# A change to a kernel

A Trainium2 kernel in raw Bass. Each change is traced through the code before it is run; then its result is given, and at the end why.

## The inputs

From the reference program:

~~~python
kernel_name = 'mk_conv_preact_d4_conv_nchw1024_r4_d56de8'
~~~

The reference program's inputs, by name, type and shape:

~~~text
x: float32 [8, 256, 16, 16]
L0_conv_conv_w: float32 [256, 281]
L0_conv_conv_b: float32 [256]
L1_conv_w_qkv: float32 [24, 8]
L1_conv_b_qkv: float32 [24]
L2_conv_W: float32 [256, 256]
L2_conv_gamma: float32 [1]
L3_conv_gate_w: float32 [8, 256]
L3_conv_w1: float32 [8, 256, 256]
L3_conv_w2: float32 [8, 256, 256]
L3_conv_w3: float32 [8, 256, 256]
~~~

## The kernel

This version passes the check below. Parts that the changes do not touch are left out, as marked.

~~~python
import concourse.bass as bass
from concourse import mybir
from contextlib import ExitStack
def conv_stack_kernel(nc, x, conv_wT, conv_cT, conv_b, qkv_blocks, qk_bias, v_bias, gram_wT, gamma,
                      gate_wT, w13T, w2T, identity, ones, group_ones, edge_mask, expert_rank,
                      before, tables,
                      out):
    fp32, bf16 = mybir.dt.float32, mybir.dt.bfloat16
    ALU, ACT, AX = mybir.AluOpType, mybir.ActivationFunctionType, mybir.AxisListType.X
    AXY = mybir.AxisListType.XY
    B, C, SIDE = x.shape[0], x.shape[1], x.shape[2]
    N = SIDE * SIDE
    P = 128
    H = C // P
    T = B * N
    TILES = T // P
    CH = 512
    NCH = T // CH
    BPC = CH // N
    GROUP = 8
    K = 5
# ... lines 22 to 25 left out
    HEADS, D = 32, C // 32
    PARTS = 3
    KR = PARTS * PARTS * D
    HPG = 4
# ... lines 30 to 38 left out
    E = gate_wT.shape[1]
    TOP = 2
    PAIRS = TOP * TILES
    SLOTS = (TOP * T + E * (P - 1)) // P
    YROWS = T + P
    YR = 4
# ... lines 45 to 47 left out
    gram_dram = nc.dram_tensor("gram_rows", (TILES, P, ROW), fp32, kind="Internal").ap()
    part_dram = nc.dram_tensor("qk_parts", (2, C, PARTS, T), bf16, kind="Internal").ap()
    row_dram = nc.dram_tensor("token_rows", (YROWS, C + E), fp32, kind="Internal").ap()
    y_dram = nc.dram_tensor("pair_rows", (TOP * T + SLOTS * P, C), fp32, kind="Internal").ap()
    ctx = ExitStack()
    with ctx:
        def sb(name, shape, dt=fp32):
            return ctx.enter_context(nc.sbuf_tensor(name, shape, dt))
        def sem(name):
            return ctx.enter_context(nc.semaphore(name))
        def view(t, off, dims, rows=P):
            width = 1
            for s in t.shape[1:]:
                width *= s
            return bass.AP(t, off, [[width, rows]] + [list(d) for d in dims])
        x_res = sb("x_res", [P, H, T])
        x_hat = sb("x_hat", [P, H, T])
        work = sb("work", [P, H * T])
        e_ring = sb("e_ring", [P, ER, UW])
        scratch = sb("scratch", [P, 6144])
        q_stack = sb("q_stack", [KR, HPG, T], bf16)
        k_stack = sb("k_stack", [KR, HPG, T], bf16)
        v_slot = sb("v_slot", [P, B * H, HPG, HPG * D])
        w13_sb = sb("w13_sb", [P, H, E * 2 * C])
        w2_sb = sb("w2_sb", [P, H, E * C])
        conv_wT_sb = sb("conv_wT_sb", [P, H, C])
# ... lines 74 to 80 stand in the diff
        gate_sb = sb("gate_sb", [P, H, E])
        ident = sb("ident", [P, P])
        ident_neg = sb("ident_neg", [P, P], bf16)
        ones_sb = sb("ones_sb", [P, P])
# ... lines 85 to 96 left out
        SPC = H * BPC
        stats = sb("stats", [P, NCH, SPC, 6])
        gn = sb("gn", [P, NCH, 4, SPC])
        gn_tmp = sb("gn_tmp", [P, NCH, SPC])
        m_bf = sb("m_bf", [P, 2, P], bf16)
        ps = ctx.enter_context(nc.psum_tensor("ps", [P, 8, CH], fp32))
        TPC = CH // P
# ... lines 104 to 115 left out
        rest = e_ring[:, 0:2, :].rearrange("p a (s c) -> p (a s) c", s=2)
# ... lines 117 to 131 left out
        y_back = [buf.rearrange("p (t c) -> p t c", t=TILES) for buf in (work[:, :], x_hat[:, :].rearrange("p h t -> p (h t)"))]
        COL = 11 * TILES * E
        POS, HI, LO = (COL + 128 + i * PAIRS for i in range(3))
# ... lines 135 to 139 left out
        GATE = EMPTY + SLOTS
        OWN_GATE = GATE + SLOTS
        AWAY = OWN_GATE + E
        HALF = TILES // 2
# ... lines 144 to 153 stand in the diff
        def bank(i):
            return ps[:, i, :]
        def s_view(off, *dims):
            return view(scratch, off, dims)
        x_in = [sem(f"x_in{c}") for c in range(NCH)]
        first_in, conv_in, consts_in, w_in = sem("first_in"), sem("conv_in"), sem("consts_in"), sem("w_in")
        pool_init = sem("pool_init")
        gn_sums = [sem(f"gn_sums{k}") for k in range(4)]
# ... lines 162 to 168 stand in the diff
        parts_out = [sem(f"parts_out{n}") for n in range(2 * H)]
        cor_done, cor_tr, cor_t_done, y_done, relu_done, x1_done = (
            sem(n) for n in ("cor_done", "cor_tr", "cor_t_done", "y_done", "relu_done", "x1_done"))
        qk_done, part1, rest_done, part2, part3 = (
            sem(n) for n in ("qk_done", "part1", "rest_done", "part2", "part3"))
        v_done, v_stored = sem("v_done"), sem("v_stored")
        stack_in = [sem(f"stack_in{i}") for i in range(HPG)]
        scores_done, max_done, sub_done, exp_done, sum_done, ln_done = (
            sem(n) for n in ("scores_done", "max_done", "sub_done", "exp_done", "sum_done", "ln_done"))
        r_done, norm_done, pv_done = (sem(n) for n in ("r_done", "norm_done", "pv_done"))
        v_slot_ready = [sem(f"v_slot_ready{i}") for i in range(HPG)]
        acc_out, acc_tr, x2_added = (sem(n) for n in ("acc_out", "acc_tr", "x2_added"))
        tr2_done, xt_done, cx_done, cx_out, xx_done, xx_out, o_done, x3_done, xsum_done = (
            sem(n) for n in ("tr2_done", "xt_done", "cx_done", "cx_out", "xx_done", "xx_out", "o_done", "x3_done",
                             "xsum_done"))
        logits_done, logits_read, shifted, gate_exp, comb_done, gate_own, gate_done = (
            sem(n) for n in ("logits_done", "logits_read", "shifted", "gate_exp", "comb_done", "gate_own", "gate_done"))
        h_done, gelu_done, gated_done, gtr_done, gt_done, ye_done, ye_out = (
            sem(n) for n in ("h_done", "gelu_done", "gated_done", "gtr_done", "gt_done", "ye_done", "ye_out"))
        rtr_done, row_done, row_out, zero_out = sem("rtr_done"), sem("row_done"), sem("row_out"), sem("zero_out")
# ... lines 189 to 192 left out
        y_out = [sem(f"y_out{i}") for i in range(YR)]
        y_sum = sem("y_sum")
        xtr_done, xt_out = sem("xtr_done"), sem("xt_out")
        y_in = [sem(f"y_in{b}") for b in range(B)]
# ... lines 197 to 213 left out
        def score_banks(v):
            return ps[:, 2 * (v % SLOT):2 * (v % SLOT) + 2, :]
        def quarter(q):
            return slice((q % 2) * TILES + (q // 2) * HALF, (q % 2) * TILES + (q // 2 + 1) * HALF)
        def later_than(U, k):
# ... lines 219 to 225 stand in the diff
                for h in range(H):
                    sp.dma_start(x_res[:, h, c * CH:(c + 1) * CH].rearrange("p (b n) -> p b n", b=BPC),
                                 x[c * BPC:(c + 1) * BPC, h * P:(h + 1) * P].rearrange("b p y x -> p b (y x)")
                                 ).then_inc(x_in[c], 16)
                if c == 0:
# ... lines 231 to 242 stand in the diff
            for c in range(NCH):
                sp.wait_ge(gram_row, TPC * (c + 1))
                sp.dma_start(gram_dram[c * TPC:(c + 1) * TPC].rearrange("t p r -> p t r"),
                             view(scratch, GST + (c % 2) * TPC * ROW, [[ROW, TPC], [1, ROW]])
                             ).then_inc(gram_out[c], 16)
                sp.wait_ge(gram_out[c], 16)
                skew = bass.AP(gram_dram.tensor, c * TPC * P * ROW, [[ROW + 1, P], [P * ROW, TPC], [1, WIN]])
                sp.dma_start(view(scratch, BAND + c * TPC * WIN, [[WIN, TPC], [1, WIN]]), skew
                             ).then_inc(band_in[c], 16)
# ... lines 252 to 277 stand in the diff
                sp.wait_ge(scores_done, 4 * (i + 1))
                load_stack(1, i)
            for g in range(1, NG - 1):
                for i in range(HPG):
                    sp.wait_ge(scores_done, g * UPG + 4 * (i + 1))
                    load_stack(g + 1, i)
                    sp.dma_start(*weights[(g - 1) * HPG + i]).then_inc(w_in, 16)
            assert (NG - 2) * HPG == len(weights)
            for c in range(NCH):
                sp.wait_ge(row_done, BPC * (c + 1))
                sp.dma_start(row_dram[c * CH:(c + 1) * CH, 0:C].rearrange("(t p) c -> p t c", p=P),
                             rows[:, c * TPC:(c + 1) * TPC]).then_inc(row_out, 16)
            sp.wait_ge(comb_done, 1)
            sp.dma_start(row_dram[0:T, C:C + E].rearrange("(t p) e -> p t e", p=P),
                         s_view(7 * TILES * E, [E, TILES], [1, E])).then_inc(row_out, 16)
# ... lines 293 to 302 stand in the diff
                             x_res[:, :, b * N:(b + 1) * N]).then_inc(out_done, 16)
            sp.wait_ge(out_done, 16 * B)
        @block.gpsimd
        def _(pool):
# ... lines 307 to 312 stand in the diff
                                        parts[s // 2][:, s % 2, 1, c * CH:(c + 1) * CH], ALU.subtract).then_inc(part3, 1)
            def weights(U, u):
                pool.wait_ge(r_done, U + 1)
# ... lines 316 to 321 left out
            for b in range(B):
                pool.wait_ge(xhat_act, B * 2 + b + 1)
                pool.wait_ge(xhat_dve, B * 2 + b + 1)
                nc.gpsimd.tensor_tensor(x_res[:, :, b * N:(b + 1) * N], x_res[:, :, b * N:(b + 1) * N],
                                        x_hat[:, :, b * N:(b + 1) * N], ALU.add).then_inc(xsum_done, 1)
            for q in range(4):
                pool.wait_ge(hi_hot, q + 1)
                js = quarter(q)
                nc.gpsimd.tensor_tensor(hot_hi[:, 0, js], hot_hi[:, 2, js], view(tab, TILE0 + js.start, [[1, HALF], [0, SLOTS]]),
                                        ALU.mult).then_inc(hi_tiled, 1)
# ... lines 332 to 353 left out
        def _(act):
# ... lines 355 to 364 left out
            def deviation(k, c, n=1):
                act.wait_ge(gn_var, gn_calls(k, c))
                power(gn[:, c:c + n, 2], gn[:, c:c + n, 1], gn_rstd)
            def normalise(k, c):
                act.wait_ge(gn_coef, gn_calls(k, c))
                for i in range(BPC):
                    cols = slice((c * BPC + i) * N, (c * BPC + i + 1) * N)
                    nc.scalar.activation(x_hat[:, 0, cols], x_res[:, 0, cols], ACT.Identity,
                                         bias=gn[:, c, 3, i:i + 1], scale=gn[:, c, 2, i:i + 1]).then_inc(xhat_act, 1)
# ... lines 374 to 376 left out
            def squares_of(c):
                act.wait_ge(xhat_act, BPC * (c + 1))
                act.wait_ge(xhat_dve, BPC * (c + 1))
                nc.scalar.activation(view(work, c * CH, [[T, H], [1, CH]]), x_hat[:, :, c * CH:(c + 1) * CH],
                                     ACT.Square).then_inc(sq_done, 1)
            def inverse_norms(c):
                act.wait_ge(n2_floor, c + 1)
                power(rnorm[c], rnorm[c], rn_done)
            def conv_out(d):
                if d == 0:
                    act.wait_ge(conv_in, 16 * CONV)
                for o in range(H):
                    act.wait_ge(y_done, H * d + o + 1)
                    if d >= 1:
                        act.wait_ge(x1_done, d)
                    nc.scalar.activation(view(scratch, YB + o * CH, [[1, CH]]), bank(CONV_BANK[d % 2][o]), ACT.Relu,
                                         bias=conv_b_sb[:, o:o + 1]).then_inc(relu_done, 1)
            def first_part(n):
                s, c = QK_TILES[n]
                act.wait_ge(qk_done, n + 1)
# ... lines 397 to 403 stand in the diff
                nc.scalar.activation(parts[s // 2][:, s % 2, 1, c * CH:(c + 1) * CH], rest[:, n % 4], ACT.Copy).then_inc(part2, 1)
            def qk_tile(n):
                first_part(n)
                if n >= 1:
                    second_part(n - 1)
            deviation(0, 0)
            normalise(0, 0)
# ... lines 411 to 442 stand in the diff
            nc.scalar.activation(ones_bf[:], ones_sb[:], ACT.Copy).then_inc(act_chain, 1)
            chain[0] += 2
            def fill_v(g, i):
                nc.scalar.activation(view(v_slot, i * (HPG * D + D), [[HPG * HPG * D, B * H], [1, D]]),
                                     view(work, g * (HPG * D) + i * D, [[C, B * H], [1, D]]),
                                     ACT.Copy).then_inc(v_slot_ready[i], 1)
            def exponentials(U, v, u):
                act.wait_ge(sub_done, U + 1)
                if later_than(U, ER):
# ... lines 452 to 458 stand in the diff
                nc.scalar.activation(s_ln[:, u % 2], s_sum[:, u % 2], ACT.Ln).then_inc(ln_done, 1)
            def inverse(U, u):
                act.wait_ge(ln_done, U + 1)
# ... lines 462 to 464 left out
            def evacuate(g):
                act.wait_ge(pv_done, g * UPG)
                nc.scalar.activation(o_sb, bank(6), ACT.Copy).then_inc(acc_out, 1)
            def attention_step(U, v, u, g, has):
# ... lines 469 to 475 left out
                if u in (0, 1, 2, LAG) and has(u + 1) and has(0):
                    i = min(u, HPG - 1)
                    act.wait_ge(pv_done, g * UPG - 4 * (HPG - 1 - i))
# ... lines 479 to 522 left out
            def slot_step(s, r, body):
                if body(s):
# ... lines 525 to 527 left out
                    nc.scalar.activation(x_turned[:, r % 2], ps[:, 2 + r % 2, 0:C], ACT.Copy).then_inc(xt_out, 1)
                if body(s - 1):
# ... lines 530 to 532 left out
                    nc.scalar.activation(gelu1[:, (r + 1) % 2], ps[:, (r + 1) % 2, 0:C], ACT.Gelu).then_inc(gelu_done, 1)
                if body(s - 2):
                    act.wait_ge(gtr_done, s - 1)
                    if not isinstance(s, int) or s >= 4:
# ... lines 537 to 542 stand in the diff
            def count(ins):
                chain[0] += 1
                ins.then_inc(dve_chain, 1)
# ... lines 546 to 549 left out
            def statistics(k, c):
                for h in range(H):
                    for i in range(BPC):
                        b = c * BPC + i
                        count(nc.vector.bn_stats(stats[:, c, h * BPC + i], x_res[:, h, b * N:(b + 1) * N]))
                dve.wait_ge(dve_chain, chain[0])
                square, mean, scaled = (view(stats, c * SPC * 6 + i, [[6, SPC], [3, 2]]) for i in range(3))
                link(nc.vector.tensor_tensor(square, mean, mean, ALU.mult))
                nc.vector.scalar_tensor_tensor(out=square, in0=scaled, scalar=2.0 / N, in1=square, op0=ALU.mult,
                                               op1=ALU.add).then_inc(gn_sums[k], 1)
            def variance(k, c, n=1):
                dve.wait_ge(gn_group, gn_calls(k, c))
                pg = view(ps, GN_BANK[k] * CH, [[2 * SPC, n], [2, SPC], [1, 2]])
                mean, var, tmp = gn[:, c:c + n, 0], gn[:, c:c + n, 1], gn_tmp[:, 0:n]
                link(nc.vector.tensor_copy(mean, pg[:, :, :, 1]))
# ... lines 565 to 571 stand in the diff
                link(nc.vector.scalar_tensor_tensor(out=tmp, in0=rstd, scalar=-0.5, in1=rstd, op0=ALU.mult, op1=ALU.mult))
                link(nc.vector.tensor_tensor(tmp, tmp, var, ALU.mult))
                link(nc.vector.scalar_tensor_tensor(out=rstd, in0=tmp, scalar=1.5, in1=rstd, op0=ALU.add, op1=ALU.mult))
# ... lines 575 to 595 stand in the diff
                    q0 = (t // 2) * N + (P - REACH if hb else 0)
                    nc.vector.tensor_tensor(view(scratch, off, [[1, ROW - REACH]]), ps[:, 2 + i % 2, 0:ROW - REACH],
                                            rnorm[c][:, q0:q0 + ROW - REACH], ALU.mult).then_inc(gram_row, 1)
            def turned_correlations(d):
                dve.wait_ge(cor_tr, d + 1)
                nc.vector.tensor_tensor(cor_t[:, d * CH:(d + 1) * CH], ps[0:NK, 0, :], rnorm[d][0:NK], ALU.mult
                                        ).then_inc(cor_t_done, 1)
            def correlations(d):
                dve.wait_ge(band_in[d], 16)
                if d == 0:
                    dve.wait_ge(conv_in, 16 * CONV)
                nc.vector.tensor_tensor(view(scratch, COR + d * TPC * NK, [[NK, TPC], [K, K], [1, K]]),
                                        view(scratch, BAND + d * TPC * WIN, [[WIN, TPC], [1, K], [SIDE, K]]),
                                        view(mask_sb, 0, [[0, TPC], [1, K], [0, K]]), ALU.mult).then_inc(cor_done, 1)
            def add_conv(d):
                dve.wait_ge(relu_done, H * (d + 1))
                xr = x_res[:, :, d * CH:(d + 1) * CH]
                nc.vector.tensor_tensor(xr, xr, view(scratch, YB, [[CH, H], [1, CH]]), ALU.add).then_inc(x1_done, 1)
                dve.wait_ge(x1_done, d + 1)
            def qk_tile(n):
                s, c = QK_TILES[n]
                dve.wait_ge(part1, n + 1)
                if n == 3:
# ... lines 619 to 631 stand in the diff
            second_half(0, 0)
            for c in range(1, NCH):
                dve.wait_ge(x_in[c], 16 * H)
# ... lines 635 to 673 stand in the diff
            def maximum(U, v, u):
                dve.wait_ge(scores_done, U + 1)
                if later_than(U, 2):
# ... lines 677 to 679 left out
            def total(U, u):
# ... lines 681 to 683 left out
                nc.vector.tensor_reduce(s_sum[:, u % 2], by_position(e_ring[:, u % ER, :]), AXY, ALU.add).then_inc(sum_done, 1)
            def add_heads(g, group):
                dve.wait_ge(acc_tr, group)
                xr = view(x_res, g * (HPG * D) - HPG * D, [[T, H], [N, B], [1, HPG * D]])
                nc.vector.tensor_tensor(xr, xr, view(ps, 7 * CH, [[N, H], [HPG * D, B], [1, HPG * D]]),
                                        ALU.add).then_inc(x2_added, 1)
# ... lines 690 to 703 left out
            def choose(c, chunks, call, last=False):
                tiles = chunks * TPC
# ... lines 706 to 825 left out
            pos, hi = (s_view(o, [1, PAIRS]) for o in (POS, HI))
# ... lines 827 to 853 left out
            def slot_step(s, r, body):
# ... lines 855 to 869 left out
                if body(s - 3):
                    dve.wait_ge(ye_done, s - 2)
                    if not isinstance(s, int) or s >= 7:
                        dve.wait_ge(y_out[(r + 1) % YR], (s - r) * (16 // YR) + 16 * ((r - 3) // YR))
                    nc.vector.tensor_scalar(y_rows[:, (r + 1) % YR], ps[:, 6 + (r + 1) % 2, 0:C],
                                            view(scratch, (s - 3) + GATE, [[1, 1]]), None, ALU.mult).then_inc(ye_out, 1)
            slot_steps(dve, slot_step)
            for i in range(B + 1):
                if i < B:
                    dve.wait_ge(y_in[i], 16 * TOP)
                    nc.vector.tensor_tensor(y_back[0][:, H * i:H * (i + 1)], y_back[0][:, H * i:H * (i + 1)],
                                            y_back[1][:, H * i:H * (i + 1)], ALU.add).then_inc(y_sum, 1)
# ... lines 882 to 887 left out
        @block.tensor
        def _(pe):
            def group_norm(k, c, n=1):
# ... lines 891 to 898 stand in the diff
                last.then_inc(gn_group, 1)
            def normed(k, b):
                pe.wait_ge(xhat_act, B * k + b + 1)
# ... lines 902 to 915 stand in the diff
                    i, hb = c * TPC + t, t % 2
                    if i >= 2:
                        pe.wait_ge(gram_row, i - 1)
                    q0 = (i // 2) * N + (P - REACH if hb else 0)
                    for h in range(H):
                        last = nc.tensor.matmul(ps[:, 2 + i % 2, 0:ROW - REACH], x_hat[:, h, i * P:(i + 1) * P],
                                                x_hat[:, h, q0:q0 + ROW - REACH], start=(h == 0), stop=(h == H - 1))
                    last.then_inc(gram_done, 1)
            def conv_features(d, o):
                if d == 0:
                    pe.wait_ge(conv_in, 16 * CONV)
                normed(0, BPC * (d + 1) - 1)
                if d >= 2:
                    pe.wait_ge(relu_done, H * (d - 2) + o + 1)
                for h in range(H):
                    nc.tensor.matmul(bank(CONV_BANK[d % 2][o]), conv_wT_sb[:, h, o * P:(o + 1) * P],
# ... lines 932 to 937 stand in the diff
                    last = nc.tensor.transpose(ps[0:NK, 0, t * P:(t + 1) * P],
                                               view(scratch, COR + (d * TPC + t) * NK, [[1, NK]]), ident[:])
                last.then_inc(cor_tr, 1)
            def conv_correlations(d):
                pe.wait_ge(cor_t_done, d + 1)
                for o in range(H):
                    nc.tensor.matmul(bank(CONV_BANK[d % 2][o]), conv_cT_sb[:, o * P:(o + 1) * P], cor_t[:, d * CH:(d + 1) * CH],
                                     start=False, stop=True).then_inc(y_done, 1)
            def qk_tile(n):
                s, c = QK_TILES[n]
# ... lines 948 to 999 stand in the diff
                    last = nc.tensor.matmul(view(ps, 2 * (v % SLOT) * CH + (b // 2) * (2 * P) + b % 2, [[2, P]]),
                                            k_stack[:, i, b * N + mh * P:b * N + (mh + 1) * P],
                                            q_stack[:, i, b * N + nh * P:b * N + (nh + 1) * P],
# ... lines 1003 to 1011 left out
            def product(U, u, g):
                i, mh, nh = u // 4, (u // 2) % 2, u % 2
# ... lines 1014 to 1031 left out
            def attention_step(U, v, u, g, has):
# ... lines 1033 to 1035 left out
                    subtract(U - 1, v - 1, (u - 1) % UPG)
                if has(LAG):
                    product(U - LAG, (u - LAG) % UPG, g)
# ... lines 1039 to 1044 stand in the diff
            group_norm(2, 1)
            def logits(c):
                normed(3, BPC * (c + 1) - 1)
# ... lines 1048 to 1170 left out
            for b in range(B):
                pe.wait_ge(y_sum, b + 1)
                if b >= 2:
# ... lines 1174 to 1180 stand in the diff
            L3_conv_gate_w, L3_conv_w1, L3_conv_w2, L3_conv_w3):
    import numpy as np
    f = np.float32
    C, P, D, S, K = 256, 128, 8, 16, 5
    E = L3_conv_w1.shape[0]
# ... lines 1186 to 1196 left out
    TILES, T = 16, 2048
    SLOTS = (2 * T + E * (P - 1)) // P
# ... lines 1199 to 1201 left out
    return {
# ... lines 1203 to 1207 left out
        "qk_bias": np.stack([np.tile(b_qkv[:D], P // D), np.tile(b_qkv[D:2 * D], P // D)], 1),
# ... lines 1209 to 1238 left out
~~~

## The check

Each version is built for the chip and then run in the instruction-level simulator with its race detector on. The run must end, and the outputs must be finite and agree with the reference within bounds. A version can fail by a data race, a semaphore race, a deadlock, NaN or inf, wrong values, a read of memory that it has not written, or a refusal by the build. The simulator fills memory that was never written with NaN and refuses most reads of bytes that still belong to an earlier tile.

## Change 1, to the kernel above

~~~diff
--- before.py
+++ after.py
@@ -74,7 +74,8 @@
         conv_cT_sb = sb("conv_cT_sb", [NK, C])
         conv_b_sb = sb("conv_b_sb", [P, H])
         qkv_sb = sb("qkv_sb", [P, 3, P])
-        qk_bias_sb = sb("qk_bias_sb", [P, 2])
+        qk_bias_sb = sb("qk_bias_sb", [P, 3])
+        k_wT_sb = sb("k_wT_sb", [P, P])
         v_bias_sb = sb("v_bias_sb", [P, D])
         gram_wT_sb = sb("gram_wT_sb", [P, H, C])
         gamma_sb = sb("gamma_sb", [P, 1])
@@ -144,10 +145,13 @@
         RANK_BANK, ROW_BANK = 3, (5, 0)
         HUGE = 3.0e38
         v_all = work[:, :].rearrange("p (t c) -> p t c", t=TILES)
-        GN_BANK = (5, 5, 7, 7)
+        GN_BANK = (0, 5, 7, 7)
         QK_TILES = [(s, c) for half in range(H) for c in range(NCH) for s in (2 * half, 2 * half + 1)]
-        QK_BANK = [2 + n % 2 if n < 2 * NCH else n % 4 for n in range(2 * H * NCH)]
+        QK_BANK = [2 + n % 2 if n < 4 else n % 4 for n in range(2 * H * NCH)]
         NORM_BANK = 5
+        V_COUNT = (0, 1, 0, 1, 1, 1, 1, 1, 1, 1, 1, 1, 1, 1, 2, 2)
+        V_TILES = [range(sum(V_COUNT[:n]), sum(V_COUNT[:n + 1])) for n in range(2 * H * NCH)]
+        RH = P // D
         def gn_calls(k, c):
             return (1 if c == 0 else 2) if k == 0 else 2 + NCH * (k - 1) + c + 1
         CONV_BANK = ((6, 7), (1, 4))
@@ -162,7 +166,8 @@
         gn_group, gn_var, gn_rstd, gn_coef = (sem("gn_" + n) for n in ("group", "var", "rstd", "coef"))
         xhat_act, xhat_dve = sem("xhat_act"), sem("xhat_dve")
         dve_chain, act_chain = sem("dve_chain"), sem("act_chain")
-        sq_done, n2_done, n2_floor, rn_done, fn_done = (sem(n) for n in ("sq_done", "n2_done", "n2_floor", "rn_done", "fn_done"))
+        sq_done, sq_sum, n2_done, n2_floor, rn_done = (sem(n) for n in ("sq_done", "sq_sum", "n2_done", "n2_floor", "rn_done"))
+        k_turned = sem("k_turned")
         gram_done, gram_row = sem("gram_done"), sem("gram_row")
         gram_out = [sem(f"gram_out{c}") for c in range(NCH)]
         band_in = [sem(f"band_in{c}") for c in range(NCH)]
@@ -219,7 +224,7 @@
             return not isinstance(U, int) or U >= k
         assert (SLOTS - 7) % XR == 0 and UPG % ER == 0
         block = ctx.enter_context(nc.Block())
-        FIRST, CONV, LATER = 3, 4, 9
+        FIRST, CONV, LATER = 3, 4, 10
         @block.sync
         def _(sp):
             for c in range(NCH):
@@ -231,12 +236,12 @@
                     for dst, src in ((conv_wT_sb[:], conv_wT.rearrange("h p o -> p h o")), (mask_sb[:], edge_mask),
                                      (conv_cT_sb[:], conv_cT), (conv_b_sb[:], conv_b)):
                         sp.dma_start(dst, src).then_inc(conv_in, 16)
-            later = ((qkv_sb[:], qkv_blocks.rearrange("s p o -> p s o")), (qk_bias_sb[:], qk_bias), (v_bias_sb[:], v_bias),
+            later = ((qkv_sb[:], qkv_blocks.rearrange("s p o -> p s o")), (qk_bias_sb[:, 0:2], qk_bias), (qk_bias_sb[:, 2:3], bass.AP(qk_bias.tensor, 1, [[2, D], [2 * D, RH], [1, 1]])), (v_bias_sb[:], v_bias),
                      (gram_wT_sb[:], gram_wT.rearrange("h p o -> p h o")), (gamma_sb[:], gamma),
                      (gate_sb[:], gate_wT.rearrange("(h p) e -> p h e", p=P)), (rank_sb[:], expert_rank),
                      (before_sb[:], before), (tab[:], tables))
             for dst, src in later:
-                sp.dma_start(dst, src).then_inc(consts_in, 16)
+                sp.dma_start(dst, src, allow_slow_non_contiguous=True).then_inc(consts_in, 16)
             sp.wait_ge(pool_init, 2)
             zeros = v_slot[:, :].rearrange("p a h d -> p (a h d)")
             sp.dma_start(row_dram[T:YROWS], zeros[:, 0:C + E]).then_inc(zero_out, 16)
@@ -252,26 +257,26 @@
             weights = ([(w13_sb[:, h, n * 2 * C:(n + 1) * 2 * C], w13T[h, :, n * 2 * C:(n + 1) * 2 * C]) for n in range(E) for h in range(H)]
                        + [(w2_sb[:, f, n * 2 * C:(n + 1) * 2 * C], w2T[f, :, n * 2 * C:(n + 1) * 2 * C]) for n in range(E // 2) for f in range(2)])
             def load_stack(g, i):
-                row = (g * HPG + i) * D * PARTS * T
-                sp.dma_start(q_stack[:, i, :], bass.AP(part_dram.tensor, row, [[0, PARTS], [T, D * PARTS], [1, T]])
+                head = g * HPG + i
+                half, r = head // RH, head % RH
+                sp.dma_start(q_stack[:, i, :], bass.AP(part_dram.tensor, head * D * PARTS * T, [[0, PARTS], [T, D * PARTS], [1, T]])
                              ).then_inc(stack_in[i], 16)
-                for a in range(PARTS):
-                    k_src = bass.AP(part_dram.tensor, row + C * PARTS * T + a * T, [[PARTS * T, D], [0, PARTS], [1, T]])
-                    sp.dma_start(k_stack[a * PARTS * D:(a + 1) * PARTS * D, i, :], k_src).then_inc(stack_in[i], 16)
-            def store_parts(h, s, lo, hi, n):
-                sp.wait_ge(part3, n)
-                sp.dma_start(bass.AP(part_dram.tensor, (s * C + h * P) * PARTS * T + lo, [[PARTS * T, P], [T, PARTS], [1, hi - lo]]),
+                sp.dma_start(k_stack[:, i, :], bass.AP(part_dram.tensor, (C + half * P) * PARTS * T + r * T,
+                                                       [[RH * T, PARTS * D], [0, PARTS], [1, T]])).then_inc(stack_in[i], 16)
+            def store_parts(h, s, lo, hi):
+                row, part = ((PARTS * T, T), (T, P * T))[s]
+                sp.dma_start(bass.AP(part_dram.tensor, (s * C + h * P) * PARTS * T + lo, [[row, P], [part, PARTS], [1, hi - lo]]),
                              parts[h][:, s, :, lo:hi]).then_inc(parts_out[2 * h + s], 16)
-            for s in range(2):
-                store_parts(0, s, 0, T - CH, 2 * NCH - 3 + s)
-            for s in range(2):
-                store_parts(0, s, T - CH, T, 2 * NCH - 1 + s)
+            for n in range(2 * NCH):
+                sp.wait_ge(part3, n + 1)
+                store_parts(0, n % 2, n // 2 * CH, (n // 2 + 1) * CH)
             for n in range(2):
-                sp.wait_ge(parts_out[n], 32)
+                sp.wait_ge(parts_out[n], 16 * NCH)
             for i in range(HPG):
                 load_stack(0, i)
             for s in range(2):
-                store_parts(1, s, 0, T, 4 * NCH - 1 + s)
+                sp.wait_ge(part3, 4 * NCH - 1 + s)
+                store_parts(1, s, 0, T)
             for n in range(2, 4):
                 sp.wait_ge(parts_out[n], 16)
             for i in range(HPG):
@@ -293,10 +298,8 @@
             for i in range(YR):
                 sp.wait_ge(y_out[i], 16 * ((SLOTS - i + YR - 1) // YR))
             for b in range(B):
-                for k in range(TOP):
-                    sp.dma_start(y_back[k][:, H * b:H * (b + 1)],
-                                 y_dram[k * T + b * N:k * T + (b + 1) * N].rearrange("(t p) c -> p t c", p=P)
-                                 ).then_inc(y_in[b], 16)
+                sp.dma_start(y_back[0][:, H * b:H * (b + 1)], y_dram[b * N:(b + 1) * N].rearrange("(p t) c -> p t c", p=P)
+                             ).then_inc(y_in[b], 16)
             for b in range(B):
                 sp.wait_ge(x4_done, b + 1)
                 sp.dma_start(out[b].rearrange("(h p) y x -> p h (y x)", p=P),
@@ -307,6 +310,10 @@
             nc.gpsimd.memset(view(scratch, GST, [[1, 2 * TPC * ROW]]), 0.0).then_inc(pool_init, 1)
             nc.gpsimd.memset(v_slot[:], 0.0).then_inc(pool_init, 1)
             pool.wait_ge(pool_init, 2)
+            for c in range(NCH):
+                pool.wait_ge(sq_done, c + 1)
+                sq = [work[:, h * T + c * CH:h * T + (c + 1) * CH] for h in range(H)]
+                nc.gpsimd.tensor_tensor(sq[0], sq[0], sq[1], ALU.add).then_inc(sq_sum, 1)
             for n, (s, c) in enumerate(QK_TILES):
                 pool.wait_ge(part2, n + 1)
                 nc.gpsimd.tensor_tensor(parts[s // 2][:, s % 2, 2, c * CH:(c + 1) * CH], rest[:, n % 4],
@@ -397,7 +404,7 @@
                 if n == 2 * NCH:
                     act.wait_ge(x1_done, NCH)
                 nc.scalar.activation(parts[s // 2][:, s % 2, 0, c * CH:(c + 1) * CH], bank(QK_BANK[n]), ACT.Identity,
-                                     bias=qk_bias_sb[:, s % 2:s % 2 + 1]).then_inc(part1, 1)
+                                     bias=qk_bias_sb[:, 2 * (s % 2):2 * (s % 2) + 1]).then_inc(part1, 1)
             def second_part(n):
                 s, c = QK_TILES[n]
                 act.wait_ge(rest_done, n + 1)
@@ -411,32 +418,30 @@
             squares_of(0)
             inverse_norms(0)
             deviation(0, 1, NCH - 1)
-            for c in (1, 2):
+            for c in range(1, NCH):
                 normalise(0, c)
                 squares_of(c)
-            inverse_norms(1)
-            normalise(0, 3)
-            squares_of(3)
+            for c in range(1, NCH):
+                inverse_norms(c)
+            act.wait_ge(consts_in, 16 * LATER)
+            nc.scalar.activation(k_wT_sb[:].rearrange("p (d r) -> p d r", d=D), view(qkv_sb, P, [[1, D], [D, RH]]), ACT.Copy
+                                 ).then_inc(k_turned, 1)
             conv_out(0)
-            inverse_norms(2)
-            conv_out(1)
-            inverse_norms(3)
             deviation(1, 0)
             normalise(1, 0)
+            conv_out(1)
+            deviation(1, 1)
+            normalise(1, 1)
             conv_out(2)
-            act.wait_ge(consts_in, 16 * LATER)
-            deviation(1, 1)
             qk_tile(0)
-            normalise(1, 1)
-            qk_tile(1)
             conv_out(3)
             deviation(1, 2)
             normalise(1, 2)
+            qk_tile(1)
+            deviation(1, 3)
             qk_tile(2)
-            qk_tile(3)
-            deviation(1, 3)
             normalise(1, 3)
-            for n in range(4, 2 * H * NCH):
+            for n in range(3, 2 * H * NCH):
                 qk_tile(n)
             second_part(2 * H * NCH - 1)
             nc.scalar.activation(before_bf[:], before_sb[:], ACT.Copy).then_inc(act_chain, 1)
@@ -452,7 +457,7 @@
                     act.wait_ge(pv_done, U - ER + 1)
                 elif U == 2:
                     for s in range(2):
-                        act.wait_ge(parts_out[s], 32)
+                        act.wait_ge(parts_out[s], 16 * NCH)
                 nc.scalar.activation(e_ring[:, u % ER, :], score_banks(v), ACT.Exp).then_inc(exp_done, 1)
             def logarithm(U, u):
                 act.wait_ge(sum_done, U + 1)
@@ -537,6 +542,11 @@
                         act.wait_ge(ye_done, s - 3)
                     nc.scalar.activation(gated_t[:, r % 2], ps[:, 4 + r % 2, 0:C], ACT.Copy).then_inc(gt_done, 1)
             slot_steps(act, slot_step)
+            for i in range(YR):
+                act.wait_ge(y_out[i], 16 * ((SLOTS - i + YR - 1) // YR))
+            for b in range(B):
+                act.dma_start(y_back[1][:, H * b:H * (b + 1)], y_dram[T + b * N:T + (b + 1) * N].rearrange("(p t) c -> p t c", p=P)
+                              ).then_inc(y_in[b], 16)
         @block.vector
         def _(dve):
             chain = [0]
@@ -565,7 +575,7 @@
                 link(nc.vector.tensor_tensor(tmp, mean, mean, ALU.mult))
                 link(nc.vector.tensor_tensor(var, pg[:, :, :, 0], tmp, ALU.subtract))
                 nc.vector.tensor_scalar(var, var, 0.0, EPS, ALU.max, ALU.add).then_inc(gn_var, 1)
-            def second_half(k, c, n=1):
+            def coefficients(k, c, n=1):
                 dve.wait_ge(gn_rstd, gn_calls(k, c))
                 mean, var, rstd = (gn[:, c:c + n, i] for i in range(3))
                 tmp = gn_tmp[:, 0:n]
@@ -575,21 +585,24 @@
                 nc.vector.scalar_tensor_tensor(out=gn[:, c:c + n, 3], in0=mean, scalar=-1.0, in1=rstd, op0=ALU.mult,
                                                op1=ALU.mult).then_inc(gn_coef, 1)
                 dve.wait_ge(gn_coef, gn_calls(k, c))
-                for j in range(c, c + n):
-                    for i in range(BPC):
-                        cols = slice((j * BPC + i) * N, (j * BPC + i + 1) * N)
-                        nc.vector.tensor_scalar(x_hat[:, 1, cols], x_res[:, 1, cols], gn[:, j, 2, BPC + i:BPC + i + 1],
-                                                gn[:, j, 3, BPC + i:BPC + i + 1], ALU.mult, ALU.add).then_inc(xhat_dve, 1)
+            def normalised_half(c):
+                for i in range(BPC):
+                    cols = slice((c * BPC + i) * N, (c * BPC + i + 1) * N)
+                    nc.vector.tensor_scalar(x_hat[:, 1, cols], x_res[:, 1, cols], gn[:, c, 2, BPC + i:BPC + i + 1],
+                                            gn[:, c, 3, BPC + i:BPC + i + 1], ALU.mult, ALU.add).then_inc(xhat_dve, 1)
+            def second_half(k, c):
+                coefficients(k, c)
+                normalised_half(c)
             def floor_of_norms(c):
                 dve.wait_ge(n2_done, c + 1)
                 nc.vector.tensor_scalar(rnorm[c], bank(NORM_BANK), EPS_NORM2, None, ALU.max).then_inc(n2_floor, 1)
-            def gram_rows(c):
+            def gram_rows(c, tiles=range(TPC)):
                 dve.wait_ge(rn_done, c + 1)
                 if c == 0:
                     dve.wait_ge(pool_init, 1)
                 if c >= 2:
                     dve.wait_ge(gram_out[c - 2], 16)
-                for t in range(TPC):
+                for t in tiles:
                     i, hb = c * TPC + t, t % 2
                     dve.wait_ge(gram_done, i + 1)
                     off = GST + (c % 2) * TPC * ROW + t * ROW + (0 if hb else REACH)
@@ -619,13 +632,14 @@
                     dve.wait_ge(y_done, H * NCH)
                 if n >= 4:
                     dve.wait_ge(part3, n - 3)
-                nc.vector.scalar_tensor_tensor(out=rest[:, n % 4], in0=bank(QK_BANK[n]), scalar=qk_bias_sb[:, s % 2:s % 2 + 1],
+                nc.vector.scalar_tensor_tensor(out=rest[:, n % 4], in0=bank(QK_BANK[n]), scalar=qk_bias_sb[:, 2 * (s % 2):2 * (s % 2) + 1],
                                                in1=parts[s // 2][:, s % 2, 0, c * CH:(c + 1) * CH], op0=ALU.add,
                                                op1=ALU.subtract).then_inc(rest_done, 1)
-                dve.wait_ge(v_done, n + 1)
-                nc.vector.tensor_tensor(v_all[:, n].rearrange("p (r d) -> p r d", d=D),
-                                        ps[:, 6 + n % 2, 0:C].rearrange("p (r d) -> p r d", d=D),
-                                        view(v_bias_sb, 0, [[0, HEADS], [1, D]]), ALU.add).then_inc(v_stored, 1)
+                for m in V_TILES[n]:
+                    dve.wait_ge(v_done, m + 1)
+                    nc.vector.tensor_tensor(v_all[:, m].rearrange("p (r d) -> p r d", d=D),
+                                            ps[:, 6 + m % 2, 0:C].rearrange("p (r d) -> p r d", d=D),
+                                            view(v_bias_sb, 0, [[0, HEADS], [1, D]]), ALU.add).then_inc(v_stored, 1)
             dve.wait_ge(x_in[0], 16 * H)
             statistics(0, 0)
             variance(0, 0)
@@ -635,39 +649,47 @@
                 statistics(0, c)
             floor_of_norms(0)
             variance(0, 1, NCH - 1)
-            gram_rows(0)
-            second_half(0, 1, NCH - 1)
-            for t in range(1, NCH):
-                floor_of_norms(t)
-                correlations(t - 1)
-                if t >= 2:
-                    add_conv(t - 2)
-                if t >= 3:
-                    variance(1, t - 3)
-                gram_rows(t)
-                if t >= 3:
-                    second_half(1, t - 3)
-                turned_correlations(t - 1)
-                if t >= 2:
-                    statistics(1, t - 2)
-            dve.wait_ge(consts_in, 16 * LATER)
-            add_conv(2)
+            gram_rows(0, range(2))
+            coefficients(0, 1, NCH - 1)
+            normalised_half(1)
+            gram_rows(0, range(2, TPC))
+            normalised_half(2)
+            normalised_half(3)
+            floor_of_norms(1)
+            correlations(0)
+            floor_of_norms(2)
+            gram_rows(1)
+            turned_correlations(0)
+            floor_of_norms(3)
+            gram_rows(2)
+            correlations(1)
+            add_conv(0)
+            gram_rows(3)
+            turned_correlations(1)
+            statistics(1, 0)
+            correlations(2)
+            variance(1, 0)
+            add_conv(1)
+            second_half(1, 0)
+            statistics(1, 1)
+            turned_correlations(2)
             correlations(3)
             variance(1, 1)
             turned_correlations(3)
+            add_conv(2)
             second_half(1, 1)
             statistics(1, 2)
+            dve.wait_ge(consts_in, 16 * LATER)
             qk_tile(0)
+            add_conv(3)
+            variance(1, 2)
+            statistics(1, 3)
+            second_half(1, 2)
             qk_tile(1)
-            variance(1, 2)
-            add_conv(3)
-            second_half(1, 2)
-            statistics(1, 3)
+            variance(1, 3)
             qk_tile(2)
-            qk_tile(3)
-            variance(1, 3)
             second_half(1, 3)
-            for n in range(4, 2 * H * NCH):
+            for n in range(3, 2 * H * NCH):
                 qk_tile(n)
             def by_position(ap):
                 return ap.rearrange("p (q n k) -> p n q k", q=BQ, k=2)
@@ -891,8 +913,8 @@
                 pe.wait_ge(gn_sums[k], c + n)
                 if (k, c) != (0, 0):
                     pe.wait_ge(gn_var, gn_calls(k, c) - 1)
-                if k < 2 and (k, c) != (0, 0):
-                    pe.wait_ge(n2_floor, 1 if k == 0 else NCH)
+                if k == 1:
+                    pe.wait_ge(n2_floor, NCH)
                 for i in range(2):
                     last = nc.tensor.matmul(view(ps, GN_BANK[k] * CH, [[2 * SPC, n], [2, SPC], [1, 2]]), group_sb[:],
                                             stats[:, c:c + n, :, 3 * i:3 * i + 2], start=(i == 0), stop=(i == 1))
@@ -902,14 +924,11 @@
                 pe.wait_ge(xhat_dve, B * k + b + 1)
             pe.wait_ge(first_in, 16 * FIRST)
             def norms(c):
-                pe.wait_ge(sq_done, c + 1)
-                pe.wait_ge(gn_var, 1 if c == 0 else 2)
+                pe.wait_ge(sq_sum, c + 1)
                 if c >= 1:
                     pe.wait_ge(n2_floor, c)
-                for h in range(H):
-                    last = nc.tensor.matmul(bank(NORM_BANK), ones_sb[:], work[:, h * T + c * CH:h * T + (c + 1) * CH],
-                                            start=(h == 0), stop=(h == H - 1))
-                last.then_inc(n2_done, 1)
+                nc.tensor.matmul(bank(NORM_BANK), ones_sb[:], work[:, c * CH:(c + 1) * CH], start=True, stop=True
+                                 ).then_inc(n2_done, 1)
             def gram(c):
                 normed(0, BPC * (c + 1) - 1)
                 for t in range(TPC):
@@ -932,6 +951,7 @@
                                      x_hat[:, h, d * CH:(d + 1) * CH], start=(h == 0), stop=False)
             def turn_correlations(d):
                 pe.wait_ge(cor_done, d + 1)
+                pe.wait_ge(gn_var, 2)
                 if d >= 1:
                     pe.wait_ge(cor_t_done, d)
                 for t in range(TPC):
@@ -948,52 +968,66 @@
                 h = s // 2
                 if n == 0:
                     pe.wait_ge(consts_in, 16 * LATER)
+                    pe.wait_ge(k_turned, 1)
                     pe.wait_ge(gram_row, TILES)
-                    pe.wait_ge(relu_done, H * (NCH - 1))
                 normed(1, BPC * (c + 1) - 1)
-                if n == 2 * NCH:
+                if n == 4:
                     pe.wait_ge(relu_done, H * NCH)
                 if n >= 2:
-                    pe.wait_ge(rest_done, n - 1 if n < 2 * NCH else n - 3)
-                nc.tensor.matmul(bank(QK_BANK[n]), qkv_sb[:, s % 2], x_hat[:, h, c * CH:(c + 1) * CH],
+                    pe.wait_ge(rest_done, n - 1 if n < 4 else n - 3)
+                nc.tensor.matmul(bank(QK_BANK[n]), k_wT_sb[:] if s % 2 else qkv_sb[:, 0], x_hat[:, h, c * CH:(c + 1) * CH],
                                  start=True, stop=True).then_inc(qk_done, 1)
-                normed(1, n // 2)
-                if n >= 2:
-                    pe.wait_ge(v_stored, n - 1)
-                for h in range(H):
-                    last = nc.tensor.matmul(ps[:, 6 + n % 2, h * P:(h + 1) * P], x_hat[:, h, n * P:(n + 1) * P],
-                                            qkv_sb[:, 2], start=True, stop=True)
-                last.then_inc(v_done, 1)
+                for m in V_TILES[n]:
+                    normed(1, m // 2)
+                    if m == 0:
+                        pe.wait_ge(relu_done, H * (NCH - 1))
+                    if m >= 2:
+                        pe.wait_ge(v_stored, m - 1)
+                    for h in range(H):
+                        last = nc.tensor.matmul(ps[:, 6 + m % 2, h * P:(h + 1) * P], x_hat[:, h, m * P:(m + 1) * P],
+                                                qkv_sb[:, 2], start=True, stop=True)
+                    last.then_inc(v_done, 1)
+            def keep_busy(b, n):
+                for _ in range(n):
+                    nc.tensor.matmul(bank(b), ones_sb[:], view(ones_sb, 0, [[0, TPC], [1, P]]), start=True, stop=True)
             group_norm(0, 0)
             conv_features(0, 0)
             norms(0)
             group_norm(0, 1, NCH - 1)
             gram(0)
             conv_features(0, 1)
-            for t in range(1, NCH):
-                norms(t)
-                conv_features(t, 0)
-                if t >= 3:
-                    group_norm(1, t - 3)
-                gram(t)
-                turn_correlations(t - 1)
-                conv_features(t, 1)
-                conv_correlations(t - 1)
+            conv_features(1, 0)
+            norms(1)
+            conv_features(1, 1)
+            norms(2)
+            gram(1)
+            turn_correlations(0)
+            norms(3)
+            gram(2)
+            conv_correlations(0)
+            gram(3)
+            conv_features(2, 0)
+            turn_correlations(1)
+            conv_features(2, 1)
+            conv_correlations(1)
+            group_norm(1, 0)
+            conv_features(3, 0)
+            turn_correlations(2)
+            conv_features(3, 1)
+            conv_correlations(2)
+            turn_correlations(3)
             group_norm(1, 1)
             qk_tile(0)
-            turn_correlations(3)
-            qk_tile(1)
             conv_correlations(3)
             group_norm(1, 2)
-            qk_tile(2)
-            qk_tile(3)
+            qk_tile(1)
             group_norm(1, 3)
-            for n in range(4, 2 * H * NCH):
+            for n in range(2, 2 * H * NCH):
                 qk_tile(n)
             def scores(U, v, u, g):
                 i, mh, nh = u // 4, (u // 2) % 2, u % 2
                 if u % 4 == 0:
-                    pe.wait_ge(stack_in[i], (g + 1) * ((PARTS + 1) * 16))
+                    pe.wait_ge(stack_in[i], (g + 1) * 32)
                 if later_than(U, SLOT):
                     pe.wait_ge(exp_done, U - SLOT + 1)
                 for b in range(B):
@@ -1039,6 +1073,7 @@
                 if u == LAG + 1 and has(LAG + 2):
                     transpose_heads(g)
             pe.wait_ge(rest_done, 2 * H * NCH)
+            keep_busy(0, 3)
             attention_steps(pe, attention_step)
             transpose_heads(NG)
             group_norm(2, 0)
@@ -1174,7 +1209,7 @@
                     pe.wait_ge(x4_done, b - 1)
                 for h in range(H):
                     for nh in range(2):
-                        last = nc.tensor.transpose(ps[:, b % 2, h * N + nh * P:h * N + (nh + 1) * P],
+                        last = nc.tensor.transpose(view(ps, (b % 2) * CH + h * N + nh, [[2, P]]),
                                                    y_back[0][:, 2 * b + nh, h * P:(h + 1) * P], ident[:])
                 last.then_inc(ytr_done, 1)
 def _arrays(x, L0_conv_conv_w, L0_conv_conv_b, L1_conv_w_qkv, L1_conv_b_qkv, L2_conv_W, L2_conv_gamma,
~~~

### Trace

1. Hunks in order.
 - `qk_bias_sb` becomes [P, 3] and `k_wT_sb` [P, P] is added.
 - `GN_BANK[0]` moves from 5 to 0, `QK_BANK` changes for n in 4..7, and `V_COUNT`, `V_TILES` and `RH` are new.
 - Semaphores `sq_sum` and `k_turned` arrive, `fn_done` goes, and `LATER` becomes 10.
 - SP: an extra bias DMA, a new K layout in `load_stack` and `store_parts`, and `y_back` split between SP and ACT.
 - Pool: adds the two halves of the squares in `work`.
 - ACT: bias columns, a reordered prologue, the `k_wT_sb` copy and closing DMAs.
 - DVE: `second_half` split in two, `gram_rows(c, tiles)`, V tiles per `V_TILES`, a reordered prologue.
 - PE: waits in `group_norm`, `norms` and `turn_correlations`, `qk_tile` with V tiles, `keep_busy`, a reordered prologue, `stack_in` at 32 per group, and a strided final transpose.

2. Constants. With B=8, N=256 and T=2048: CH=512, NCH=4, BPC=2, H=2, TPC=4, D=8, RH=16. `later` now holds 10 DMAs: qkv, two bias, v_bias, gram_wT, gamma, gate, rank, before, tab. That equals `LATER`. `V_COUNT` has 16 entries: 1 from index 1, 11 ones at indices 3 to 13, and 4 from the last two. The sum is 16 tiles, as needed.

3. Bias column. Does row d*16+r get the K bias of row r*8+d? The source is offset 1 with `[[2, D], [2 * D, RH], [1, 1]]`, so element (d, r) sits at 1 + 2d + 16r, which is column 1 of row 8r+d. The copy into `k_wT_sb` reads `view(qkv_sb, P, [[1, D], [D, RH]])`, element d + 8r of block 1, in the same order. The copy comes after `consts_in` 160, and so do the reads of the bias column. The mapping agrees.

4. K parts. The store places partition p and part a at (a*128 + p)*T. The load reads from r*T in 24 steps of 16*T, so step j = 8a + d reads row a*128 + d*16 + r. That is part a of p = d*16 + r. Two DMAs per stack give 32, and the wait is `(g + 1) * 32`. Consistent.

5. Bank 0. Group norm k=0 now shares it with `turn_correlations`. Can the transpose overwrite statistics that are still being read? `pe.wait_ge(gn_var, 2)` follows the second `variance`, whose reads of `pg` are linked ahead of the `gn_var` increment. Bank 5 holds norms and then k=1 statistics, and `pe.wait_ge(n2_floor, NCH)` separates those.

6. QK banks. n=4 takes bank 0 after `conv_correlations(3)`, which waited for `cor_t_done` 4, hence after the DVE read. n=5 takes bank 1 after `relu_done` 8. n=6 takes bank 2, last used by n=2, behind `rest_done` 3. n=15 takes bank 3, last used by n=11, behind `rest_done` 12. V tile 0 takes bank 6 after `relu_done` 6, past the relus of `conv_out(2)`. These are ordered.

7. Squares. ACT raises `sq_done`, Pool adds and raises `sq_sum`, PE reads `work[:, c * CH:...]` and raises `n2_done`, and DVE waits for that in `floor_of_norms`. V writes to `work` come later on DVE, past `floor_of_norms(3)`. The operands are all in SBUF, so GpSimd may take them.

8. Prologue run by hand, since three queues were reordered. DVE passes `floor_of_norms(1)` at `n2_done` 2 and `correlations(0)` once `band_in[0]` lands, then `floor_of_norms(2)`, `gram_rows(1)` and `turned_correlations(0)`. PE supplies these with `norms(1)`, `norms(2)`, `gram(1)` and `turn_correlations(0)`. PE's `norms(3)` needs `n2_floor` 3, already raised; DVE `floor_of_norms(3)` follows.

9. Next, DVE `gram_rows(2)`, `correlations(1)`, `add_conv(0)`. The last waits `relu_done` 2 from ACT `conv_out(0)`, which needs `y_done` 2 from PE `conv_correlations(0)`. Before it, ACT passes `inverse_norms(1..3)`, with `n2_floor` 4 already raised, and `consts_in`. This closes. Then come `gram_rows(3)`, `turned_correlations(1)`, `statistics(1, 0)`, `correlations(2)`, and `variance(1, 0)` at `gn_group` 3. PE reaches `group_norm(1, 0)` after `conv_correlations(1)`, which needs only `cor_t_done` 2. DVE raises `gn_var` to 3.

10. DVE now executes `add_conv(1)`, and after it `second_half(1, 0)`. `add_conv(1)` begins with `dve.wait_ge(relu_done, H * (d + 1))`, that is 4. Who raises `relu_done` from 2 to 4? Among the printed lines only `conv_out` does, so `conv_out(1)` must run.

11. The new ACT order is `conv_out(0)`, `deviation(1, 0)`, `normalise(1, 0)`, `conv_out(1)`. `deviation(1, 0)` waits `gn_var` 3, which is reached. `normalise(1, 0)` starts with `act.wait_ge(gn_coef, gn_calls(k, c))`; `gn_calls(1, 0)` = 2 + 4*0 + 0 + 1 = 3.

12. `gn_coef` is raised in `coefficients`: once for (0, 0), once for (0, 1, 3), giving 2. The third comes from `second_half(1, 0)`, which stands behind `add_conv(1)` on DVE. So ACT waits for DVE's third `gn_coef` while DVE waits for ACT's `conv_out(1)`. Could either queue run ahead? The Trainium skill's PSUM page says the ScalarE and VectorE queues are strict FIFO, so neither wait can be bypassed.

13. The old order confirms the difference: ACT ran `conv_out(1)` before `deviation(1, 0)` and `normalise(1, 0)`. In the new order `relu_done` stops at 2 and `gn_coef` at 2. PE stops too: `conv_features(3, 0)` needs `relu_done` 3.

14. Remaining places. `keep_busy(0, 3)`, the strided transposes and the ACT `y_back` loads lie after the stall and are not reached. The token order `(p t)` matches the `[[2, P]]` output step, since tile nh holds tokens 2p + nh.

15. Weighing: the accesses met before the stall are ordered by the quoted waits, and no new operand looks illegal. The cycle between ACT `normalise(1, 0)` and DVE `add_conv(1)` does not depend on timing, so a deadlock in the prologue is expected.

Verdict before the run: it deadlocks (chance of passing: 3 in 100).

### Result

The version deadlocked.

~~~text
DeadlockException: Deadlock detected!
simulate(): machine quiescent with 28 timeline(s) still parked — deadlock:
  core 0 I-2484: parked on SemWait { wait: SyncWait { sync_type: semaphore, id: 145, ant_name: Some("relu_done"), wait_mode: sem_ge_imm, wait_value: Some(4), wait_reg: None }, receive_overhead_ns: 7 }
  core 0 I-285: parked on SemWait { wait: SyncWait { sync_type: semaphore, id: 150, ant_name: Some("part2"), wait_mode: sem_ge_imm, wait_value: Some(1), wait_reg: None }, receive_overhead_ns: 35 }
[cut]
~~~

## Trying a fix

Steps 10 to 12 found it: the parked `relu_done` wait for 4 is DVE's `add_conv(1)`, and Pool's `part2` wait for 1 is downstream. `add_conv(2)` before `second_half(1, 1)` repeats the slip. Swapping both DVE pairs supplies `gn_coef` 3 and 4 and keeps ACT's order; the message is cut.

~~~diff
--- before.py
+++ after.py
@@ -670,6 +670,6 @@
             correlations(2)
             variance(1, 0)
+            second_half(1, 0)
             add_conv(1)
-            second_half(1, 0)
             statistics(1, 1)
             turned_correlations(2)
@@ -677,6 +677,6 @@
             variance(1, 1)
             turned_correlations(3)
+            second_half(1, 1)
             add_conv(2)
-            second_half(1, 1)
             statistics(1, 2)
             dve.wait_ge(consts_in, 16 * LATER)
~~~

`second_half(1, 0)` needs only `gn_rstd` 3, so ACT reaches `conv_out(1)`; `second_half(1, 1)` does the same for `conv_out(2)`. Each `add_conv` still precedes its chunk's `statistics`, and `conv_out(3)` still finds `x1_done` 3. Overwriting `x_hat` stays behind the PE reads through `gn_group`. No count changes. By hand the rest of the prologue closes; the remaining risk is a fault after it, in left-out lines or the new V, K and closing DMA paths. Chance of passing: 82 in 100.

The patched version passed the check.

The pass confirms that both swaps together clear the stall and that nothing the first stall hid fails the check; neither swap ran alone, and the patched version was not run on a chip. This is a cure that adds no wait. DVE's early place for `add_conv(1)` and `add_conv(2)` is given up, so `conv_out(2)` and `conv_out(3)` wait behind one more `second_half`. Calling `conv_out(1)` and `conv_out(2)` sooner on ACT, ahead of `normalise(1, 0)` and `normalise(1, 1)`, is another place to mend.

## Why change 1 failed

Two in-order engines must meet their mutual waits in compatible order; a call that feeds the other engine may not stand behind one whose own wait can be met only after the other engine has been fed. This follows from the code's waits, with the PSUM page's strict FIFO for these queues. Before the change, ACT called `conv_out(1)` ahead of `deviation(1, 0)` and `conv_out(2)` ahead of `deviation(1, 1)`, which suited DVE's order. A chip would hang too (not run).

The trace in hindsight. The forecast was right, by the true cause: steps 10 to 12 decided it, and they rest on printed lines and recount correctly. Step 13's PE wait at 3 also recounts. Step 1 is false where it says "`QK_BANK` changes for n in 4..7": the old rule gave 2, 3, 2, 3 and the new gives 0, 1, 2, 3, so only n = 4 and 5 change bank. Step 14 passed over the second cycle, at `add_conv(2)` and `normalise(1, 1)`; the patched version does not have it, though no run showed that cycle by itself. The accesses closed in steps 3 to 7 are consistent with the pass of the patched version. Step 5 rests on `link`, whose definition is left out.

To carry over. When a change reorders calls on two in-order engines, list for each call the semaphore count it needs and which call on the other engine gives it, then check every pair for a crossing, following waits through other engines where the count comes from them. After one crossing is found, check the next iteration of the same pattern too.
